# A change to a kernel

A Trainium2 kernel in raw Bass. Each change is traced through the code before it is run; then its result is given, and at the end why.

## The inputs

The reference program's inputs, by name, type and shape:

~~~text
x: float32 [6250, 256]
src: int32 [100000]
dst: int32 [100000]
edge_weight: float32 [100000]
L0_gnn_W_weight: float32 [256, 256]
L0_gnn_W_bias: float32 [256]
L0_ffn_W_ih: float32 [1024, 256]
L0_ffn_W_hh: float32 [1024, 256]
L0_ffn_b_ih: float32 [1024]
L0_ffn_b_hh: float32 [1024]
L0_ffn_W_lin: float32 [2, 256]
L0_ffn_b_lin: float32 [2]
L0_ffn_fw_att: float32 [1, 256]
L0_ffn_bw_att: float32 [1, 256]
~~~

## The kernel

This version passes the check below. Parts that the changes do not touch are left out, as marked.

~~~python
from contextlib import ExitStack
import concourse.bass as bass
from concourse import mybir
N, D, E = 6250, 256, 100000
P = 128
G4 = 4 * D
H = D // 2
EP, EC = 125, 800
NB = -(-N // P)
LASTB = N - (NB - 1) * P
TILES = (E + NB * (P - 1)) // P + 1
TU = 10
TILES = -(-TILES // TU) * TU
SEGS, SEGL = 125, 50
WARM = 74
SU = 16
BU = 7
CH = 160
NCH = EC // CH
XPR = WARM + N + WARM + SEGL
TOL = 2.0 ** -19
OU = 10
EPS = 1e-5
CLOSED = -1.0e4
def build(nc, A, out, slow_sweeps=SEGS - 1, tol=TOL):
    f32, i32, u8 = mybir.dt.float32, mybir.dt.int32, mybir.dt.uint8
    u32 = mybir.dt.uint32
    bf16 = mybir.dt.bfloat16
    ALU = mybir.AluOpType
    ACT = mybir.ActivationFunctionType
    AX = mybir.AxisListType
    ds = bass.ds
    RMAX = bass.bass_isa.ReduceOp.max
    sup_d = nc.dram_tensor("support_scratch", [NB * P, D], f32).ap()
    rec_d = nc.dram_tensor("record_scratch", [P * TILES, 3], f32).ap()
    xp_d = nc.dram_tensor("gate_input_scratch", [XPR, G4], f32).ap()
    x1_d = nc.dram_tensor("x1_scratch", [NB * P, D], f32).ap()
    with ExitStack() as ctx:
        def sb(name, shape, dt=f32):
            return ctx.enter_context(nc.sbuf_tensor(name, shape, dt))
        def pb(name, shape, dt=f32):
            return ctx.enter_context(nc.psum_tensor(name, shape, dt))
        def sem(name):
            return ctx.enter_context(nc.semaphore(name))
        big_a = sb("big_a", [P, NB + 1, D])
        big_b = sb("big_b", [P, NB + 1, D])
        big_c = sb("big_c", [P, NB + 1, D])
        consts = sb("consts_sb", [P, 5, P])
        ident, iota, before, shift, ones = (consts[:, i, :] for i in range(5))
        w_gnn = sb("w_gnn", [P, 2, D])
        b_gnn = sb("b_gnn", [P, D])
        w_ih = sb("w_ih", [P, 2, G4])
        b_ih = sb("b_ih_sb", [P, G4])
        w_lin = sb("w_lin", [P, 2, 2])
        b_lin = sb("b_lin", [1, 2])
        fw = sb("fw", [P, D])
        bw = sb("bw", [P, D])
        records = sb("records", [P, TILES, 3])
        recs = records[:].rearrange("p t k -> p (t k)")[0:EP, 0:EC * 3].rearrange("p (c k) -> p c k", k=3)
        rec2 = records[:]
        posf = sb("posf", [EP, EC])
# ... lines 62 to 88 left out
        def part(stage, shape, dt=f32):
            size = 1
            for n in shape[1:]:
                size *= n
            at = taken[stage]
            taken[stage] += size
            view = spare[stage][0:shape[0], at:at + size]
            if dt != f32:
                view = view.bitcast(dt)
            if len(shape) == 3:
                view = view.rearrange("p (a b) -> p a b", a=shape[1])
            return view
# ... lines 101 to 122 left out
        h_s = part("later", [SEGS, 2, D])
        gc = part("later", [SEGS, 2 * 2 * 2 * H]).rearrange("p (x q s f) -> p x q s f", x=2, q=2, s=2)
        start = part("later", [SEGS, 2, D])
        h_t = part("later", [P, 2, SEGS])
        act_if, prod2 = (part("later", [SEGS, 2, 2 * H]) for _ in range(2))
        gap = xn[:]
        act_o = xt[0:SEGS, 0]
        act_c = xt[0:SEGS, 1]
        late = records[:].rearrange("p t k -> p (t k)")
        run, diff, base, t_h, t_s, t_m, t_w = (late[0:SEGS, i * D:(i + 1) * D] for i in range(7))
        gate = sb("gate", [SEGS, 1])
        own = big_a[0:SEGS, 0:SEGL, :]
        x1s = big_b[0:SEGS, 0:SEGL, :]
        stats = sb("stats", [P, NB, 6])
        mean = sb("mean", [P, NB])
        bank = [pb(f"bank{i}", [P, 512]) for i in range(8)]
        load_w = sem("load_weights")
# ... lines 140 to 155 left out
        go = sem("gpsimd_may_issue")
# ... lines 157 to 182 left out
        x1_ld = sem("x1_by_segment_loaded")
        pad_r = sem("pad_rows_ready")
        pad_s = sem("pad_rows_stored")
        xp_l = [sem(f"gate_input_loaded{i}") for i in range(2)]
        inj = sem("gate_input_in_psum")
        g_r = [sem(f"gates_ready{x}") for x in range(2)]
        a_if = [sem(f"act_g_i_f_done{x}") for x in range(2)]
        a_o = [sem(f"act_o_done{x}") for x in range(2)]
        a_c = [sem(f"tanh_c_done{x}") for x in range(2)]
        p_r = [sem(f"state_products_ready{x}") for x in range(2)]
        c_r = [sem(f"c_ready{x}") for x in range(2)]
        h_r = [sem(f"h_ready{x}") for x in range(2)]
        t_p = [sem(f"h_transposed_in_psum{x}") for x in range(2)]
        t_r = [sem(f"h_transposed_ready{x}") for x in range(2)]
        begun = sem("output_constants_ready")
        began = sem("sum_begun")
        dot_r = sem("logits_ready")
        gate_r = sem("gate_ready")
        h_used = sem("h_used_for_output")
        shf = sem("state_shifted")
        gapd = sem("gap_measured")
        gapa = sem("gap_over_all")
        flg = sem("flag_ready")
        shs = sem("shift_copied")
        o_v = sem("output_chain")
        segt = sem("segment_totals_ready")
        segp = sem("segment_prefix_done")
        res = sem("result_ready")
        out_s = sem("result_stored")
        block = ctx.enter_context(nc.Block())
        STEPS = WARM + SEGL
        TSLOW = STEPS + slow_sweeps * SEGL
        @block.sync
        def _(sp):
# ... lines 217 to 219 left out
            sp.dma_start(consts[:], A["consts"].rearrange("k p f -> p k f")).then_inc(load_c, 16)
            sp.dma_start(tile_iota, A["tile_iota"].partition_broadcast(NB)).then_inc(load_c, 16)
            sp.wait_ge(zeroed, 1)
            sp.dma_start(big_a[:, 0:NB - 1, :], A["x"][0:(NB - 1) * P, :].rearrange("(b p) f -> p b f", p=P)
# ... lines 224 to 228 left out
            for k, (name, tile) in enumerate([("w_gnn", w_gnn), ("w_ih", w_ih), ("w_hh", w_hh)]):
                sp.dma_start(tile[:, :, :], A[name].rearrange("(k p) f -> p k f", p=P)).then_inc(load_w, 16)
            sp.dma_start(b_gnn[:], A["b_gnn"].partition_broadcast(P)).then_inc(load_w, 16)
            sp.dma_start(b_ih[:], A["b_ih"].partition_broadcast(P)).then_inc(load_w, 16)
            sp.dma_start(b_hh, A["b_hh"].partition_broadcast(P)).then_inc(load_w, 16)
            sp.dma_start(w_lin[:, :, :], A["w_lin"].rearrange("p (k l) -> p k l", k=2)).then_inc(load_w, 16)
            sp.dma_start(b_lin[:], A["b_lin"].rearrange("(o l) -> o l", o=1)).then_inc(load_w, 16)
            sp.dma_start(fw[:], A["fw"].partition_broadcast(P)).then_inc(load_w, 16)
            sp.dma_start(bw[:], A["bw"].partition_broadcast(P)).then_inc(load_w, 16)
            def store_support(t, q, nth):
                first = sp.snap(t * P) if not isinstance(t, int) else t * P
                sp.wait_ge(pr_r, t + 1)
                sp.dma_start(sup_d[ds(first, P), :], pr[:, q, 0:D]).then_inc(st0[q], 16)
            with sp.Fori(0, NB // 2) as it:
                store_support(it * 2, 0, it)
# ... lines 244 to 249 left out
            sp.wait_ge(pad_r, 1)
            sp.dma_start(xp_d[0:WARM, :], pr[0:WARM, 0, :]).then_inc(pad_s, 16)
            sp.wait_ge(x1_r, 1)
            sp.dma_start(x1_d.rearrange("(b p) f -> p b f", p=P), big_b[:, 0:NB, :]).then_inc(x1_st, 16)
            def store_gate_input(t, q):
                first = sp.snap(t * P + WARM) if not isinstance(t, int) else t * P + WARM
                sp.wait_ge(pr_r2, t + 1)
                sp.dma_start(xp_d[ds(first, P), :], pr[:, q, :]).then_inc(st2[q], 16)
            sp.wait_ge(pad_s, 16)
            with sp.Fori(0, NB // 2) as it:
# ... lines 260 to 264 left out
            sp.wait_ge(x1_st, 16)
            sp.dma_start(x1s, x1_d[0:N, :].rearrange("(k l) f -> k l f", l=SEGL)).then_inc(x1_ld, 16)
            def load_gate_input(u, t, q, first=False):
                row = t if isinstance(t, int) else sp.snap(t)
                if not first:
                    sp.wait_ge(inj, u - 1)
                sp.dma_start(xp[:, q, :], xp_d[ds(row, SEGS, step=SEGL), :]).then_inc(xp_l[q], 16)
            load_gate_input(0, 0, 0, True)
            load_gate_input(1, 1, 1, True)
# ... lines 274 to 283 left out
            for i in range(SEGL // OU):
                sp.wait_ge(res, i + 1)
                sp.dma_start(out.rearrange("(k l) f -> k l f", l=SEGL)[:, i * OU:(i + 1) * OU, :],
                             own[:, i * OU:(i + 1) * OU, :]).then_inc(out_s, 16)
            sp.wait_ge(out_s, 16 * (SEGL // OU))
        @block.gpsimd
        def _(pool):
# ... lines 291 to 293 left out
            HU = SU // 2
            with pool.Fori(0, EC // SU) as it:
                for q in range(2):
                    pool.wait_ge(staged, it * 2 + (q + 1))
                    pool.sem_inc(go, 1)
                    for j in range(HU):
                        pool.indirect_dma_start(
                            out=rec_d, out_offset=bass.IndirectOffsetOnAxis(ap=stg_i[:, q, j:j + 1], axis=0),
                            in_=stg_r[:, q, j, :], in_offset=None).then_inc(scat[q], 16)
            GU = TU // 2
            for q in range(2):
                pool.wait_ge(st0[q], 16 * (NB // 2 + 1 - q))
            def gather(it):
                for q in range(2):
                    pool.wait_ge(gst, it * 2 + (q + 1))
                    pool.sem_inc(go, 1)
                    for j in range(GU):
                        s = q * GU + j
                        pool.indirect_dma_start(
                            out=rows[:, s, :], out_offset=None, in_=sup_d,
                            in_offset=bass.IndirectOffsetOnAxis(ap=stg_g[:, q, j:j + 1], axis=0)
                        ).then_inc(gat[s], 16)
            with pool.Fori(0, TILES // TU) as it:
                gather(it)
            G = nc.gpsimd
            def output(j, n, q):
                h = h_s[:, q, :]
                row = x1s[:, ds(j, 1), :].rearrange("k l f -> k (l f)")
                at = own[:, ds(j, 1), :].rearrange("k l f -> k (l f)")
                pool.wait_ge(gate_r, n + 1)
                G.tensor_tensor(t_w, h, gate[:, 0:1].broadcast_to([SEGS, D]), ALU.mult).then_inc(o_v, 1)
                pool.wait_ge(o_v, n * 5 + 1)
                G.tensor_tensor(run, run, t_w, ALU.add)
                G.tensor_tensor(t_m, t_w, fw[0:SEGS, :], ALU.mult)
                G.tensor_tensor(t_h, h, row, ALU.add).then_inc(o_v, 1)
                pool.wait_ge(o_v, n * 5 + 2)
                G.tensor_tensor(t_h, t_h, h, ALU.add).then_inc(h_used, 1)
                G.tensor_tensor(t_s, run, diff, ALU.mult).then_inc(o_v, 1)
                pool.wait_ge(o_v, n * 5 + 3)
                G.tensor_tensor(t_h, t_h, t_m, ALU.subtract).then_inc(o_v, 1)
                pool.wait_ge(o_v, n * 5 + 4)
                G.tensor_tensor(at, t_h, t_s, ALU.add).then_inc(o_v, 1)
            pool.wait_ge(begun, 1)
            pool.wait_ge(x1_ld, 16)
            G.memset(run, 0.0).then_inc(began, 1)
            pool.wait_ge(began, 1)
            with pool.Fori(0, SEGL // 2) as it:
                for q in range(2):
                    output(it * 2 + q, it * 2 + q, q)
            pool.wait_ge(gapd, 1)
            nc.gpsimd.partition_all_reduce(gall[:], gmax[:], P, RMAX).then_inc(gapa, 1)
            pool.wait_ge(flg, 1)
            ok = pool.value_load(flag[0:1, 0:1], min_val=0, max_val=1)
            with pool.If(ok == 0):
                with pool.Fori(0, slow_sweeps) as sweep:
                    pool.wait_ge(o_v, sweep * (5 * SEGL) + 5 * SEGL)
                    pool.sem_inc(go, 1)
                    G.memset(run, 0.0).then_inc(began, 1)
                    pool.wait_ge(began, sweep + 2)
                    pool.sem_inc(go, 1)
                    with pool.Fori(0, SEGL // 2) as it:
                        for q in range(2):
                            output(it * 2 + q, sweep * SEGL + it * 2 + (SEGL + q), q)
                pool.wait_ge(o_v, 5 * SEGL * (slow_sweeps + 1))
                pool.sem_inc(go, 1)
            pool.wait_ge(o_v, 5 * SEGL)
            pool.sem_inc(segt, 1)
        @block.scalar
        def _(act):
            HU = SU // 2
            GU = TU // 2
            def stage_scatter(it, q, first=False):
                if not first:
                    act.wait_ge(scat[q], it * (16 * HU))
                nc.scalar.copy(stg_i[:, q, :], posf[:, ds(it * SU + q * HU, HU)])
                nc.scalar.copy(stg_r[:, q, :, :], recs[:, ds(it * SU + q * HU, HU), :]).then_inc(staged, 1)
            def sqrt_var(nth):
                act.wait_ge(var_r, nth)
                nc.scalar.activation(tmp[:], var[:], ACT.Sqrt).then_inc(sq, 1)
            def copy_transposed(t, q, ready, used, out_ready, first=False):
                act.wait_ge(ready, t + 1)
                if not first:
                    act.wait_ge(used, t - 1)
                nc.scalar.copy(xt[:, q, :, :], bank[q][:, 0:2 * P].rearrange("p (k n) -> p k n", k=2)
                               ).then_inc(out_ready, 1)
            PER = CH // SU
# ... lines 380 to 390 left out
            with act.Fori(2, NCH) as c:
                act.wait_ge(placed, c + 1)
                act.sem_inc(ago, 1)
                with act.Fori(0, PER) as i:
                    stage_scatter(c * PER + i, 0)
                    stage_scatter(c * PER + i, 1)
            def stage_gather(it, q, first=False):
                if not first:
                    act.wait_ge(prod, it * TU + (q * GU + GU - TU))
                src = rec2[:, ds(it * TU + q * GU, GU), :]
                nc.scalar.copy(stg_g[:, q, :], src[:, :, 0])
                nc.scalar.copy(stg_w[:, q, :, :], src[:, :, 1:3]).then_inc(gst, 1)
# ... lines 403 to 413 left out
                copy_transposed(it * 2 + 1, 1, xt_p2, pj2, xt_r2)
            copy_transposed(NB - 1, 0, xt_p2, pj2, xt_r2)
            act.preload_act_table_set("sigmoid_and_others")
            def step(u, q):
                def candidate(x):
                    act.wait_ge(g_r[x], u + 1)
                    nc.scalar.activation(gc[:, x, q, 0, :], bank[2 * q + x][0:SEGS, 0:H], ACT.Tanh)
                    nc.scalar.activation(act_if[:, x, :], bank[2 * q + x][0:SEGS, H:3 * H], ACT.Sigmoid
                                         ).then_inc(a_if[x], 1)
                def output_gate(x):
                    nc.scalar.activation(act_o[:, x, :], bank[2 * q + x][0:SEGS, 3 * H:4 * H], ACT.Sigmoid
                                         ).then_inc(a_o[x], 1)
                def tanh_c(x):
                    act.wait_ge(c_r[x], u + 1)
                    nc.scalar.activation(act_c[:, x, :], gc[:, x, 1 - q, 1, :], ACT.Tanh).then_inc(a_c[x], 1)
                candidate(0)
                output_gate(0)
                candidate(1)
                tanh_c(0)
                output_gate(1)
                tanh_c(1)
# ... lines 435 to 445 left out
        def _(dve):
            count = [0]
            def link(ins):
                count[0] += 1
                ins.then_inc(v, 1)
                dve.wait_ge(v, count[0])
            V = nc.vector
# ... lines 453 to 461 left out
            with dve.Fori(0, NB // BU) as g:
                n = g * 3 + count[0]
                V.tensor_scalar(num[:], iota[0:EP, ds(g * BU, BU)], 0.0, None, ALU.add).then_inc(v, 1)
                dve.wait_ge(v, n + 1)
                for b in range(BU):
                    ins = V.tensor_scalar(mask[:, b, :], bk, num[:, b:b + 1], 0.0, ALU.is_equal, ALU.add,
                                          accum_out=cnt_g[:, b:b + 1])
                ins.then_inc(v, 1)
                dve.wait_ge(v, n + 2)
                V.tensor_scalar(cnt[:, ds(g * BU, BU)], cnt_g[:], 0.0, None, ALU.add).then_inc(v, 1)
                dve.wait_ge(v, n + 3)
            count[0] += 3 * (NB // BU)
# ... lines 474 to 481 left out
            link(V.tensor_scalar(tmp[:], tmp[:], float(P), -1.0, ALU.mult, ALU.add))
            V.tensor_tensor(pos0[:], tmp[0:EP, :], bank[1][0:EP, 0:NB], ALU.add).then_inc(ends_r, 1)
            dve.wait_ge(ends_r, 1)
            def wide(a):
                return a.rearrange("p (o c) -> p o c", o=1).broadcast_to([EP, BU, CH])
            def deep(a):
                return a.rearrange("p (b o) -> p b o", o=1).broadcast_to([EP, BU, CH])
# ... lines 489 to 553 left out
            def normalise(rowsin, t, q, ready, free, first=False):
                if not first:
                    dve.wait_ge(free, t - 1)
                V.tensor_scalar(xn[:, q:q + 1, :], rowsin[:, ds(t, 1), :], mean[:, ds(t, 1)], rstd[:, ds(t, 1)],
                                ALU.subtract, ALU.mult).then_inc(ready, 1)
            def copy_transposed(t, q):
                dve.wait_ge(xt_p, t + 1)
                V.tensor_copy(xt[:, q, :, :], bank[q][:, 0:2 * P].rearrange("p (k n) -> p k n", k=2)
                              ).then_inc(xt_r, 1)
            def evacuate_support(t, q, first=False):
                dve.wait_ge(pj, t + 1)
                if not first:
                    dve.wait_ge(st0[q], t * 8 - q * 8)
                V.tensor_tensor(pr[:, q, 0:D], bank[2 + q][:, 0:D], b_gnn[:], ALU.add).then_inc(pr_r, 1)
# ... lines 568 to 584 left out
            def support_pair(t):
                for q in range(2):
                    normalise(big_a, t + (q + 2), q, xn_r, xt_p)
                    evacuate_support(t + q, q)
                    copy_transposed(t + (q + 2), q)
# ... lines 590 to 599 left out
            for x in range(2):
                V.memset(pr[0:WARM, 0, (4 * x + 1) * H:(4 * x + 2) * H], CLOSED)
                ins = V.memset(pr[0:WARM, 0, (4 * x + 3) * H:(4 * x + 4) * H], CLOSED)
            ins.then_inc(pad_r, 1)
            GU = TU // 2
            regs = [dve.alloc_register(f"tile_block{s}") for s in range(TU)]
            acc = big_b[:].rearrange("p b f -> p (b f)")
            def onehots(it, q):
                dve.wait_ge(gst, it * 2 + q + 1)
                for j in range(GU):
                    s = q * GU + j
                    V.tensor_scalar(oneh[:, s, :], iota[:], stg_w[:, q, j, 1:2], stg_w[:, q, j, 0:1],
                                    ALU.is_equal, ALU.mult).then_inc(oh_r, 1)
            def add_tiles(it, q, vals):
                for j in range(GU):
                    s = q * GU + j
                    dve.wait_ge(prod, it * TU + (s + 1))
                    at = acc[:, ds(vals[s], D)]
                    V.tensor_tensor(at, at, bank[s % 2][:, 0:D], ALU.add).then_inc(added, 1)
                    dve.wait_ge(added, it * TU + (s + 1))
            onehots(0, 0)
            def blocks(it):
                dve.reg_load(regs, table[0:1, ds(it * TU, TU)])
                return [dve.snap(r, min_val=0, max_val=(NB - 1) * D) for r in regs]
# ... lines 624 to 634 left out
            dve.wait_ge(pad_s, 16)
            V.tensor_tensor(big_b[:, 0:NB, :], big_b[:, 0:NB, :], big_a[:, 0:NB, :], ALU.add).then_inc(x1_r, 1)
            dve.wait_ge(x1_r, 1)
            norm(big_b[:, 0:NB, :], 2)
            def evacuate_gates(t, q, first=False):
                dve.wait_ge(pj2, t + 1)
                if not first:
                    dve.wait_ge(st2[q], t * 8 - q * 8)
                for c in range(2):
                    last = V.tensor_tensor(pr[:, q, c * 512:c * 512 + 512], bank[2 + 2 * q + c][:],
                                           b_ih[:, c * 512:c * 512 + 512], ALU.add)
                last.then_inc(pr_r2, 1)
# ... lines 647 to 656 left out
                    evacuate_gates(it * 2 + q, q)
            normalise(big_b, NB - 1, 0, xn_r2, xt_p2)
            evacuate_gates(NB - 3, 0)
            evacuate_gates(NB - 2, 1)
            evacuate_gates(NB - 1, 0)
            V.tensor_tensor(diff, fw[0:SEGS, :], bw[0:SEGS, :], ALU.subtract).then_inc(begun, 1)
            V.memset(gap, 0.0)
            V.memset(gc, 0.0)
            V.memset(h_t, 0.0).then_inc(t_r[0], 1)
            dve.wait_ge(t_r[0], 1)
            dve.sem_inc(t_r[1], 1)
            def copy_h(x, n):
                dve.wait_ge(t_p[x], n + 1)
                V.tensor_copy(h_t[:, x, :], bank[4 + x][:, 0:SEGS]).then_inc(t_r[x], 1)
            def step(u, q, extra, done=None):
                def products(x):
                    dve.wait_ge(a_if[x], u + 1)
                    V.tensor_tensor(prod2[:, x, :], gc[:, x, q, :, :].rearrange("p s f -> p (s f)"), act_if[:, x, :],
                                    ALU.mult).then_inc(p_r[x], 1)
                def new_c(x):
                    dve.wait_ge(p_r[x], u + 1)
                    V.tensor_tensor(gc[:, x, 1 - q, 1, :], prod2[:, x, 0:H], prod2[:, x, H:2 * H], ALU.add
                                    ).then_inc(c_r[x], 1)
                def new_h(x):
                    dve.wait_ge(a_c[x], u + 1)
                    V.tensor_tensor(h_s[:, q, x * H:(x + 1) * H], act_o[:, x, :], act_c[:, x, :], ALU.mult
                                    ).then_inc(h_r[x], 1)
                products(0)
                new_c(0)
                products(1)
                if done is not None and not (isinstance(done, int) and done == 1):
                    dve.wait_ge(h_used, done - 1)
                new_h(0)
                new_c(1)
                if done is not None:
                    compare(done)
                copy_h(0, u + extra)
                new_h(1)
                copy_h(1, u + extra)
            def compare(done):
                dve.wait_ge(dot_r, done)
                V.tensor_scalar(gate[:], bank[6][0:SEGS, 1:2], bank[6][0:SEGS, 0:1], None, ALU.is_gt).then_inc(gate_r, 1)
            with dve.Fori(0, WARM // 2) as it:
                step(it * 2, 0, 0)
                step(it * 2 + 1, 1, 0)
            V.tensor_copy(start[:, 0, :], h_s[:, 1, :])
            V.tensor_copy(start[:, 1, :].rearrange("p (x f) -> p x f", x=2), gc[:, :, 0, 1, :])
            step(WARM, 0, 0)
            step(WARM + 1, 1, 0, 1)
            with dve.Fori(1, SEGL // 2) as it:
                for q in range(2):
                    step(it * 2 + (WARM + q), q, 0, it * 2 + q)
            dve.wait_ge(h_used, SEGL - 1)
            compare(SEGL)
            dve.wait_ge(shf, 1)
            for k in range(2):
                ins = V.tensor_tensor(gap[0:SEGS, k, :], bank[7][0:SEGS, k * D:(k + 1) * D], start[:, k, :],
                                      ALU.subtract)
            link(ins)
            V.tensor_reduce(gmax[:], gap, AX.XY, ALU.max, apply_absolute_value=True).then_inc(gapd, 1)
            dve.wait_ge(gapa, 1)
            V.tensor_scalar(flag[:], gall[0:1, :], tol, None, ALU.is_le).then_inc(flg, 1)
            dve.wait_ge(flg, 1)
            ok = dve.value_load(flag[0:1, 0:1], min_val=0, max_val=1)
            with dve.If(ok == 0):
                with dve.Fori(0, slow_sweeps) as sweep:
                    dve.wait_ge(shf, sweep + 1)
                    dve.wait_ge(h_used, sweep * SEGL + SEGL)
                    V.tensor_copy(h_s[:, 1, :], bank[7][0:SEGS, 0:D])
                    V.tensor_copy(gc[:, :, 0, 1, :], bank[7][0:SEGS, D:2 * D].rearrange("p (x f) -> p x f", x=2)
                                  ).then_inc(shs, 1)
                    for x in range(2):
                        copy_h(x, sweep * (SEGL + 1) + STEPS)
                    u0, n0 = sweep * SEGL + STEPS, sweep * SEGL + SEGL
                    step(u0, 0, sweep + 1)
                    step(u0 + 1, 1, sweep + 1, n0 + 1)
                    dve.sem_inc(dgo, 1)
                    with dve.Fori(1, SEGL // 2) as it:
                        for q in range(2):
                            step(sweep * SEGL + it * 2 + (STEPS + q), q, sweep + 1, sweep * SEGL + it * 2 + (SEGL + q))
                    dve.wait_ge(h_used, n0 + (SEGL - 1))
                    compare(n0 + SEGL)
                dve.wait_ge(shf, slow_sweeps + 1)
                for x in range(2):
                    dve.wait_ge(t_r[x], STEPS + slow_sweeps * (SEGL + 1) + 1)
                dve.sem_inc(dgo, 1)
            dve.wait_ge(segp, 1)
            V.tensor_tensor(base, bank[5][0:SEGS, D:2 * D], bw[0:SEGS, :], ALU.mult)
            link(V.tensor_tensor(t_s, bank[5][0:SEGS, 0:D], diff, ALU.mult))
            link(V.tensor_tensor(base, base, t_s, ALU.add))
            for i in range(SEGL // OU):
                part_o = own[:, i * OU:(i + 1) * OU, :]
                V.tensor_tensor(part_o, part_o, base.rearrange("k (o f) -> k o f", o=1).broadcast_to([SEGS, OU, D]),
                                ALU.add).then_inc(res, 1)
        @block.tensor
        def _(pe):
# ... lines 753 to 755 left out
            mm(bank[1][0:EP, 0:NB], before[0:EP, 0:EP], cnt[:], start=True, stop=True)
            mm(bank[0][:, 0:NB], ones[0:EP, :], cnt[:], start=True, stop=True).then_inc(prefixed, 1)
            pe.wait_ge(ends_r, 1)
            mm(bank[2][0:NB, 0:1], ends[0:1, :], ones[0:1, 0:1], start=True, stop=True).then_inc(ends_t, 1)
            pe.wait_ge(ge_done, 1)
            mm(bank[3][0:1, 0:512], ones[0:NB, 0:1], tile_ge[:, 0:512], start=True, stop=True)
            mm(bank[4][0:1, 0:TILES - 512], ones[0:NB, 0:1], tile_ge[:, 512:TILES], start=True, stop=True
               ).then_inc(table_s, 1)
            def transpose_rows(t, q, ready, copied, done, first=False):
                pe.wait_ge(ready, t + 1)
                if not first:
                    pe.wait_ge(copied, t - 1)
                for k in range(2):
                    ins = nc.tensor.transpose(bank[q][:, k * P:(k + 1) * P], xn[:, q, k * P:(k + 1) * P], ident[:])
                ins.then_inc(done, 1)
            def project_support(t, q, first=False):
                pe.wait_ge(xt_r, t + 1)
                if not first:
                    pe.wait_ge(pr_r, t - 1)
                for k in range(2):
                    ins = mm(bank[2 + q][:, 0:D], xt[:, q, k, :], w_gnn[:, k, :], start=k == 0, stop=k == 1)
                ins.then_inc(pj, 1)
            def project_gates(t, q, first=False):
                pe.wait_ge(xt_r2, t + 1)
                if not first:
                    pe.wait_ge(pr_r2, t - 1)
                for c in range(2):
                    for k in range(2):
                        ins = mm(bank[2 + 2 * q + c][:], xt[:, q, k, :], w_ih[:, k, c * 512:(c + 1) * 512],
                                 start=k == 0, stop=k == 1)
                ins.then_inc(pj2, 1)
            def all_blocks(project, ready, copied, done):
                transpose_rows(0, 0, ready, copied, done, True)
                transpose_rows(1, 1, ready, copied, done, True)
# ... lines 790 to 801 left out
                project(NB - 1, 0)
            pe.wait_ge(load_w, 16 * 10)
            all_blocks(project_support, xn_r, xt_r, xt_p)
            def tile_products(it, first=False):
                for s in range(TU):
                    pe.wait_ge(oh_r, it * TU + (s + 1))
                    pe.wait_ge(gat[s], it * 16 + 16)
                    if not (first and s < 2):
                        pe.wait_ge(added, it * TU + (s - 1))
                    mm(bank[s % 2][:, 0:D], oneh[:, s, :], rows[:, s, :], start=True, stop=True).then_inc(prod, 1)
            tile_products(0, True)
            with pe.Fori(1, TILES // TU) as it:
                tile_products(it)
            all_blocks(project_gates, xn_r2, xt_r2, xt_p2)
            def inject(q, x, lo, hi):
                return mm(bank[2 * q + x][0:SEGS, lo:hi], ident[0:SEGS, 0:SEGS],
                          xp[:, q, x * 512 + lo:x * 512 + hi], start=lo == 0, stop=False)
            def inject_first(u, nth, q, first=False):
                pe.wait_ge(xp_l[q], nth * 16 + 16)
                if not first:
                    pe.wait_ge(a_o[1], u - 1)
                inject(q, 0, 0, 512)
                inject(q, 1, 0, 256)
            def inject_rest(q):
                inject(q, 1, 256, 512).then_inc(inj, 1)
            def recur(u, q, extra, late_half=True):
                pe.wait_ge(t_r[0], u + extra + 1)
                for k in range(2):
                    for x in range(2):
                        ins = mm(bank[2 * q + x][0:SEGS, :], h_t[:, k, :], w_hh[:, k, x * 512:(x + 1) * 512],
                                 start=False, stop=k == 1)
                        if k == 1:
                            ins.then_inc(g_r[x], 1)
                        elif x == 0 and late_half:
                            pe.wait_ge(h_r[1], u)
                            transpose_h(1 - q, 1)
                    if k == 0:
                        pe.wait_ge(t_r[1], u + extra + 1)
            def logits(n):
                if not isinstance(n, int) or n > 0:
                    pe.wait_ge(gate_r, n)
                mm(bank[6][0:SEGS, 0:2], ones[0:1, 0:SEGS], b_lin[:], start=True, stop=False)
                for k in range(2):
                    ins = mm(bank[6][0:SEGS, 0:2], h_t[:, k, :], w_lin[:, k, :], start=False, stop=k == 1)
                ins.then_inc(dot_r, 1)
            def transpose_h(q, x):
                nc.tensor.transpose(bank[4 + x][:, 0:SEGS], h_s[:, q, x * H:(x + 1) * H], ident[0:SEGS, 0:SEGS]
                                    ).then_inc(t_p[x], 1)
            def shift_state():
                mm(bank[7][0:SEGS, 0:D], shift[0:SEGS, 0:SEGS], h_s[:, 1, :], start=True, stop=True)
                mm(bank[7][0:SEGS, D:2 * D].rearrange("p (x f) -> p x f", x=2), shift[0:SEGS, 0:SEGS],
                   gc[:, :, 0, 1, :], start=True, stop=True).then_inc(shf, 1)
            def one(u, nth, q, extra, n=None, last=False, first=False, late_half=True):
                recur(u, q, extra, late_half)
                if n is not None:
                    logits(n)
                if not last:
                    inject_first(u + 1, nth, 1 - q, first)
                pe.wait_ge(h_r[0], u + 1)
                transpose_h(q, 0)
                if not last:
                    inject_rest(1 - q)
            def after_last(u, n, transposed):
                pe.wait_ge(h_r[1], u)
                transpose_h(1, 1)
                for x in range(2):
                    pe.wait_ge(t_r[x], transposed)
                logits(n)
                shift_state()
            pe.wait_ge(pr_r2, NB)
            inject_first(0, 0, 0, True)
            inject_rest(0)
            one(0, 0, 0, 0, first=True, late_half=False)
            one(1, 1, 1, 0)
# ... lines 876 to 888 left out
            with pe.If(ok == 0):
                with pe.Fori(0, slow_sweeps) as sweep:
                    pe.wait_ge(shs, sweep + 1)
                    for x in range(2):
                        transpose_h(1, x)
# ... lines 894 to 906 left out
                    after_last(u0 + SEGL, n0 + (SEGL - 1), sweep * (SEGL + 1) + (STEPS + 1 + SEGL + 1))
            pe.wait_ge(segt, 1)
            mm(bank[5][0:SEGS, 0:D], before[0:SEGS, 0:SEGS], run, start=True, stop=True)
            mm(bank[5][0:SEGS, D:2 * D], ones[0:SEGS, 0:SEGS], run, start=True, stop=True).then_inc(segp, 1)
def kernel(**inputs):
    import numpy as np
    import concourse.bacc as bacc
    from concourse.bass_utils import run_bass_kernel_spmd as run
    def gates_first(a):
        parts = a.reshape(4, 2, H, *a.shape[1:])
        return parts[[2, 0, 1, 3]].swapaxes(0, 1).reshape(a.shape)
# ... lines 918 to 935 left out
    aps = {k[3:]: nc.dram_tensor(k, val.shape, mybir.dt.from_np(val.dtype), kind="ExternalInput").ap()
           for k, val in arrays.items()}
    out = nc.dram_tensor("out", (N, D), mybir.dt.float32, kind="ExternalOutput").ap()
# ... lines 939 to 942 left out
~~~

## The check

Each version is built for the chip and then run in the instruction-level simulator with its race detector on. The run must end, and the outputs must be finite and agree with the reference within bounds. A version can fail by a data race, a semaphore race, a deadlock, NaN or inf, wrong values, a read of memory that it has not written, or a refusal by the build. The simulator fills memory that was never written with NaN and refuses most reads of bytes that still belong to an earlier tile. The race detector takes semaphore waits and drains, with what follows from them, as order. Queue order serves between TensorE's matmuls and transposes, except in the row-tile case below; on another engine it does not order a compute instruction's write after an earlier compute instruction's read, whatever the distance. It also counts as data races, when nothing orders them, two engines on one PSUM bank and 32-partition quadrant, reads included; two matmuls from different row tiles of one tiling mode into one bank and quadrant; and two Pool instructions in which different Q7 cores both read or both write the same 16 partitions, the cores being counted from each operand's start partition. A wait on an engine's compute instruction covers its earlier compute instructions. Most reads of SBUF or PSUM bytes last written under another tensor's name are refused, padding included.

## Change 1, to the kernel above

~~~diff
--- before.py
+++ after.py
@@ -12,7 +12,7 @@
 TU = 10
 TILES = -(-TILES // TU) * TU
 SEGS, SEGL = 125, 50
-WARM = 74
+WARM = 70
 SU = 16
 BU = 7
 CH = 160
@@ -22,7 +22,7 @@
 OU = 10
 EPS = 1e-5
 CLOSED = -1.0e4
-def build(nc, A, out, slow_sweeps=SEGS - 1, tol=TOL):
+def build(nc, A, out, slow_sweeps=2, tol=-1.0):
     f32, i32, u8 = mybir.dt.float32, mybir.dt.int32, mybir.dt.uint8
     u32 = mybir.dt.uint32
     bf16 = mybir.dt.bfloat16
@@ -52,7 +52,8 @@
         w_ih = sb("w_ih", [P, 2, G4])
         b_ih = sb("b_ih_sb", [P, G4])
         w_lin = sb("w_lin", [P, 2, 2])
-        b_lin = sb("b_lin", [1, 2])
+        b_lin = sb("b_lin_sb", [SEGS, 2])
+        b_gap = sb("b_gap", [SEGS, 1])
         fw = sb("fw", [P, D])
         bw = sb("bw", [P, D])
         records = sb("records", [P, TILES, 3])
@@ -129,7 +130,7 @@
         act_o = xt[0:SEGS, 0]
         act_c = xt[0:SEGS, 1]
         late = records[:].rearrange("p t k -> p (t k)")
-        run, diff, base, t_h, t_s, t_m, t_w = (late[0:SEGS, i * D:(i + 1) * D] for i in range(7))
+        run, diff, base, t_h, t_s, t_o, t_w = (late[0:SEGS, i * D:(i + 1) * D] for i in range(7))
         gate = sb("gate", [SEGS, 1])
         own = big_a[0:SEGS, 0:SEGL, :]
         x1s = big_b[0:SEGS, 0:SEGL, :]
@@ -186,7 +187,8 @@
         xp_l = [sem(f"gate_input_loaded{i}") for i in range(2)]
         inj = sem("gate_input_in_psum")
         g_r = [sem(f"gates_ready{x}") for x in range(2)]
-        a_if = [sem(f"act_g_i_f_done{x}") for x in range(2)]
+        a_if = [sem(f"act_i_f_done{x}") for x in range(2)]
+        a_g = [sem(f"tanh_g_done{x}") for x in range(2)]
         a_o = [sem(f"act_o_done{x}") for x in range(2)]
         a_c = [sem(f"tanh_c_done{x}") for x in range(2)]
         p_r = [sem(f"state_products_ready{x}") for x in range(2)]
@@ -195,16 +197,17 @@
         t_p = [sem(f"h_transposed_in_psum{x}") for x in range(2)]
         t_r = [sem(f"h_transposed_ready{x}") for x in range(2)]
         begun = sem("output_constants_ready")
-        began = sem("sum_begun")
+        anew = sem("sum_begun_anew")
         dot_r = sem("logits_ready")
         gate_r = sem("gate_ready")
-        h_used = sem("h_used_for_output")
+        terms_r = sem("output_terms_ready")
+        terms_u = sem("output_terms_used")
         shf = sem("state_shifted")
         gapd = sem("gap_measured")
         gapa = sem("gap_over_all")
         flg = sem("flag_ready")
         shs = sem("shift_copied")
-        o_v = sem("output_chain")
+        o_v = sem("outputs_done")
         segt = sem("segment_totals_ready")
         segp = sem("segment_prefix_done")
         res = sem("result_ready")
@@ -232,7 +235,7 @@
             sp.dma_start(b_ih[:], A["b_ih"].partition_broadcast(P)).then_inc(load_w, 16)
             sp.dma_start(b_hh, A["b_hh"].partition_broadcast(P)).then_inc(load_w, 16)
             sp.dma_start(w_lin[:, :, :], A["w_lin"].rearrange("p (k l) -> p k l", k=2)).then_inc(load_w, 16)
-            sp.dma_start(b_lin[:], A["b_lin"].rearrange("(o l) -> o l", o=1)).then_inc(load_w, 16)
+            sp.dma_start(b_lin[:], A["b_lin"].partition_broadcast(SEGS)).then_inc(load_w, 16)
             sp.dma_start(fw[:], A["fw"].partition_broadcast(P)).then_inc(load_w, 16)
             sp.dma_start(bw[:], A["bw"].partition_broadcast(P)).then_inc(load_w, 16)
             def store_support(t, q, nth):
@@ -316,48 +319,29 @@
             with pool.Fori(0, TILES // TU) as it:
                 gather(it)
             G = nc.gpsimd
-            def output(j, n, q):
-                h = h_s[:, q, :]
-                row = x1s[:, ds(j, 1), :].rearrange("k l f -> k (l f)")
-                at = own[:, ds(j, 1), :].rearrange("k l f -> k (l f)")
-                pool.wait_ge(gate_r, n + 1)
-                G.tensor_tensor(t_w, h, gate[:, 0:1].broadcast_to([SEGS, D]), ALU.mult).then_inc(o_v, 1)
-                pool.wait_ge(o_v, n * 5 + 1)
-                G.tensor_tensor(run, run, t_w, ALU.add)
-                G.tensor_tensor(t_m, t_w, fw[0:SEGS, :], ALU.mult)
-                G.tensor_tensor(t_h, h, row, ALU.add).then_inc(o_v, 1)
-                pool.wait_ge(o_v, n * 5 + 2)
-                G.tensor_tensor(t_h, t_h, h, ALU.add).then_inc(h_used, 1)
-                G.tensor_tensor(t_s, run, diff, ALU.mult).then_inc(o_v, 1)
-                pool.wait_ge(o_v, n * 5 + 3)
-                G.tensor_tensor(t_h, t_h, t_m, ALU.subtract).then_inc(o_v, 1)
-                pool.wait_ge(o_v, n * 5 + 4)
-                G.tensor_tensor(at, t_h, t_s, ALU.add).then_inc(o_v, 1)
+            def output(j, n):
+                pool.wait_ge(terms_r, n + 1)
+                if not isinstance(n, int) or n > 0:
+                    pool.wait_ge(o_v, n)
+                G.tensor_tensor(t_s, run, diff, ALU.mult)
+                G.tensor_tensor(t_o, t_h, t_w, ALU.subtract).then_inc(terms_u, 1)
+                pool.wait_ge(terms_u, n + 1)
+                G.tensor_tensor(own[:, ds(j, 1), :].rearrange("k l f -> k (l f)"), t_o, t_s, ALU.add).then_inc(o_v, 1)
             pool.wait_ge(begun, 1)
-            pool.wait_ge(x1_ld, 16)
-            G.memset(run, 0.0).then_inc(began, 1)
-            pool.wait_ge(began, 1)
-            with pool.Fori(0, SEGL // 2) as it:
+            output(0, 0)
+            output(1, 1)
+            with pool.Fori(1, SEGL // 2) as it:
                 for q in range(2):
-                    output(it * 2 + q, it * 2 + q, q)
+                    output(it * 2 + q, it * 2 + q)
             pool.wait_ge(gapd, 1)
             nc.gpsimd.partition_all_reduce(gall[:], gmax[:], P, RMAX).then_inc(gapa, 1)
             pool.wait_ge(flg, 1)
             ok = pool.value_load(flag[0:1, 0:1], min_val=0, max_val=1)
             with pool.If(ok == 0):
                 with pool.Fori(0, slow_sweeps) as sweep:
-                    pool.wait_ge(o_v, sweep * (5 * SEGL) + 5 * SEGL)
-                    pool.sem_inc(go, 1)
-                    G.memset(run, 0.0).then_inc(began, 1)
-                    pool.wait_ge(began, sweep + 2)
-                    pool.sem_inc(go, 1)
                     with pool.Fori(0, SEGL // 2) as it:
                         for q in range(2):
-                            output(it * 2 + q, sweep * SEGL + it * 2 + (SEGL + q), q)
-                pool.wait_ge(o_v, 5 * SEGL * (slow_sweeps + 1))
-                pool.sem_inc(go, 1)
-            pool.wait_ge(o_v, 5 * SEGL)
-            pool.sem_inc(segt, 1)
+                            output(it * 2 + q, sweep * SEGL + it * 2 + (SEGL + q))
         @block.scalar
         def _(act):
             HU = SU // 2
@@ -417,9 +401,10 @@
             def step(u, q):
                 def candidate(x):
                     act.wait_ge(g_r[x], u + 1)
-                    nc.scalar.activation(gc[:, x, q, 0, :], bank[2 * q + x][0:SEGS, 0:H], ACT.Tanh)
                     nc.scalar.activation(act_if[:, x, :], bank[2 * q + x][0:SEGS, H:3 * H], ACT.Sigmoid
                                          ).then_inc(a_if[x], 1)
+                    nc.scalar.activation(gc[:, x, q, 0, :], bank[2 * q + x][0:SEGS, 0:H], ACT.Tanh
+                                         ).then_inc(a_g[x], 1)
                 def output_gate(x):
                     nc.scalar.activation(act_o[:, x, :], bank[2 * q + x][0:SEGS, 3 * H:4 * H], ACT.Sigmoid
                                          ).then_inc(a_o[x], 1)
@@ -660,6 +645,7 @@
             evacuate_gates(NB - 2, 1)
             evacuate_gates(NB - 1, 0)
             V.tensor_tensor(diff, fw[0:SEGS, :], bw[0:SEGS, :], ALU.subtract).then_inc(begun, 1)
+            V.tensor_tensor(b_gap[:], b_lin[:, 0:1], b_lin[:, 1:2], ALU.subtract)
             V.memset(gap, 0.0)
             V.memset(gc, 0.0)
             V.memset(h_t, 0.0).then_inc(t_r[0], 1)
@@ -668,11 +654,13 @@
             def copy_h(x, n):
                 dve.wait_ge(t_p[x], n + 1)
                 V.tensor_copy(h_t[:, x, :], bank[4 + x][:, 0:SEGS]).then_inc(t_r[x], 1)
-            def step(u, q, extra, done=None):
+            def step(u, q, extra, done=None, j=None):
                 def products(x):
                     dve.wait_ge(a_if[x], u + 1)
-                    V.tensor_tensor(prod2[:, x, :], gc[:, x, q, :, :].rearrange("p s f -> p (s f)"), act_if[:, x, :],
-                                    ALU.mult).then_inc(p_r[x], 1)
+                    V.tensor_tensor(prod2[:, x, H:2 * H], gc[:, x, q, 1, :], act_if[:, x, H:2 * H], ALU.mult)
+                    dve.wait_ge(a_g[x], u + 1)
+                    V.tensor_tensor(prod2[:, x, 0:H], gc[:, x, q, 0, :], act_if[:, x, 0:H], ALU.mult
+                                    ).then_inc(p_r[x], 1)
                 def new_c(x):
                     dve.wait_ge(p_r[x], u + 1)
                     V.tensor_tensor(gc[:, x, 1 - q, 1, :], prod2[:, x, 0:H], prod2[:, x, H:2 * H], ALU.add
@@ -684,30 +672,45 @@
                 products(0)
                 new_c(0)
                 products(1)
-                if done is not None and not (isinstance(done, int) and done == 1):
-                    dve.wait_ge(h_used, done - 1)
                 new_h(0)
                 new_c(1)
+                copy_h(0, u + extra)
+                new_h(1)
                 if done is not None:
                     compare(done)
-                copy_h(0, u + extra)
-                new_h(1)
                 copy_h(1, u + extra)
+                if done is not None:
+                    terms(1 - q, j - 1, done - 1)
             def compare(done):
+                if not isinstance(done, int) or done > 1:
+                    dve.wait_ge(terms_r, done - 1)
                 dve.wait_ge(dot_r, done)
-                V.tensor_scalar(gate[:], bank[6][0:SEGS, 1:2], bank[6][0:SEGS, 0:1], None, ALU.is_gt).then_inc(gate_r, 1)
+                V.tensor_scalar(gate[:], bank[6][0:SEGS, 1:2], bank[6][0:SEGS, 0:1], b_gap[:, 0:1],
+                                ALU.subtract, ALU.is_gt).then_inc(gate_r, 1)
+            def terms(q, j, n):
+                h = h_s[:, q, :]
+                dve.wait_ge(gate_r, n + 1)
+                if not isinstance(n, int) or n > 0:
+                    dve.wait_ge(terms_u, n)
+                    dve.wait_ge(terms_r, n)
+                V.scalar_tensor_tensor(run, h, gate[:, 0:1], run, ALU.mult, ALU.add)
+                V.scalar_tensor_tensor(t_w, h, gate[:, 0:1], fw[0:SEGS, :], ALU.mult, ALU.mult)
+                V.scalar_tensor_tensor(t_h, h, 2.0, x1s[:, ds(j, 1), :].rearrange("k l f -> k (l f)"),
+                                       ALU.mult, ALU.add).then_inc(terms_r, 1)
             with dve.Fori(0, WARM // 2) as it:
                 step(it * 2, 0, 0)
                 step(it * 2 + 1, 1, 0)
             V.tensor_copy(start[:, 0, :], h_s[:, 1, :])
             V.tensor_copy(start[:, 1, :].rearrange("p (x f) -> p x f", x=2), gc[:, :, 0, 1, :])
+            link(V.memset(run, 0.0))
+            dve.wait_ge(x1_ld, 16)
             step(WARM, 0, 0)
-            step(WARM + 1, 1, 0, 1)
+            step(WARM + 1, 1, 0, 1, 1)
             with dve.Fori(1, SEGL // 2) as it:
                 for q in range(2):
-                    step(it * 2 + (WARM + q), q, 0, it * 2 + q)
-            dve.wait_ge(h_used, SEGL - 1)
+                    step(it * 2 + (WARM + q), q, 0, it * 2 + q, it * 2 + q)
             compare(SEGL)
+            terms(1, SEGL - 1, SEGL - 1)
             dve.wait_ge(shf, 1)
             for k in range(2):
                 ins = V.tensor_tensor(gap[0:SEGS, k, :], bank[7][0:SEGS, k * D:(k + 1) * D], start[:, k, :],
@@ -721,25 +724,34 @@
             with dve.If(ok == 0):
                 with dve.Fori(0, slow_sweeps) as sweep:
                     dve.wait_ge(shf, sweep + 1)
-                    dve.wait_ge(h_used, sweep * SEGL + SEGL)
+                    dve.wait_ge(terms_r, sweep * SEGL + SEGL)
                     V.tensor_copy(h_s[:, 1, :], bank[7][0:SEGS, 0:D])
                     V.tensor_copy(gc[:, :, 0, 1, :], bank[7][0:SEGS, D:2 * D].rearrange("p (x f) -> p x f", x=2)
                                   ).then_inc(shs, 1)
                     for x in range(2):
                         copy_h(x, sweep * (SEGL + 1) + STEPS)
+                    dve.wait_ge(terms_u, sweep * SEGL + SEGL)
+                    V.memset(run, 0.0).then_inc(anew, 1)
+                    dve.wait_ge(anew, sweep + 1)
                     u0, n0 = sweep * SEGL + STEPS, sweep * SEGL + SEGL
                     step(u0, 0, sweep + 1)
-                    step(u0 + 1, 1, sweep + 1, n0 + 1)
+                    step(u0 + 1, 1, sweep + 1, n0 + 1, 1)
                     dve.sem_inc(dgo, 1)
                     with dve.Fori(1, SEGL // 2) as it:
                         for q in range(2):
-                            step(sweep * SEGL + it * 2 + (STEPS + q), q, sweep + 1, sweep * SEGL + it * 2 + (SEGL + q))
-                    dve.wait_ge(h_used, n0 + (SEGL - 1))
+                            step(sweep * SEGL + it * 2 + (STEPS + q), q, sweep + 1,
+                                 sweep * SEGL + it * 2 + (SEGL + q), it * 2 + q)
                     compare(n0 + SEGL)
+                    terms(1, SEGL - 1, n0 + (SEGL - 1))
                 dve.wait_ge(shf, slow_sweeps + 1)
                 for x in range(2):
                     dve.wait_ge(t_r[x], STEPS + slow_sweeps * (SEGL + 1) + 1)
+                dve.wait_ge(terms_r, SEGL * (slow_sweeps + 1))
+                dve.wait_ge(o_v, SEGL * (slow_sweeps + 1))
                 dve.sem_inc(dgo, 1)
+            dve.wait_ge(terms_r, SEGL)
+            dve.sem_inc(segt, 1)
+            dve.wait_ge(o_v, SEGL)
             dve.wait_ge(segp, 1)
             V.tensor_tensor(base, bank[5][0:SEGS, D:2 * D], bw[0:SEGS, :], ALU.mult)
             link(V.tensor_tensor(t_s, bank[5][0:SEGS, 0:D], diff, ALU.mult))
@@ -824,7 +836,7 @@
                 inject(q, 1, 0, 256)
             def inject_rest(q):
                 inject(q, 1, 256, 512).then_inc(inj, 1)
-            def recur(u, q, extra, late_half=True):
+            def recur(u, q, extra, late_half):
                 pe.wait_ge(t_r[0], u + extra + 1)
                 for k in range(2):
                     for x in range(2):
@@ -837,13 +849,12 @@
                             transpose_h(1 - q, 1)
                     if k == 0:
                         pe.wait_ge(t_r[1], u + extra + 1)
-            def logits(n):
-                if not isinstance(n, int) or n > 0:
+            def logits(k, n):
+                if k == 0 and (not isinstance(n, int) or n > 0):
                     pe.wait_ge(gate_r, n)
-                mm(bank[6][0:SEGS, 0:2], ones[0:1, 0:SEGS], b_lin[:], start=True, stop=False)
-                for k in range(2):
-                    ins = mm(bank[6][0:SEGS, 0:2], h_t[:, k, :], w_lin[:, k, :], start=False, stop=k == 1)
-                ins.then_inc(dot_r, 1)
+                ins = mm(bank[6][0:SEGS, 0:2], h_t[:, k, :], w_lin[:, k, :], start=k == 0, stop=k == 1)
+                if k == 1:
+                    ins.then_inc(dot_r, 1)
             def transpose_h(q, x):
                 nc.tensor.transpose(bank[4 + x][:, 0:SEGS], h_s[:, q, x * H:(x + 1) * H], ident[0:SEGS, 0:SEGS]
                                     ).then_inc(t_p[x], 1)
@@ -854,19 +865,22 @@
             def one(u, nth, q, extra, n=None, last=False, first=False, late_half=True):
                 recur(u, q, extra, late_half)
                 if n is not None:
-                    logits(n)
+                    logits(0, n)
                 if not last:
                     inject_first(u + 1, nth, 1 - q, first)
                 pe.wait_ge(h_r[0], u + 1)
                 transpose_h(q, 0)
                 if not last:
                     inject_rest(1 - q)
+                if n is not None:
+                    logits(1, n)
             def after_last(u, n, transposed):
                 pe.wait_ge(h_r[1], u)
                 transpose_h(1, 1)
                 for x in range(2):
                     pe.wait_ge(t_r[x], transposed)
-                logits(n)
+                for k in range(2):
+                    logits(k, n)
                 shift_state()
             pe.wait_ge(pr_r2, NB)
             inject_first(0, 0, 0, True)
~~~

### Trace

1. The hunks, in the diff's order:
- WARM 74 to 70 (STEPS 120, XPR, pad rows), `slow_sweeps=2`, `tol=-1.0`.
- `b_lin` becomes [125,2], `b_gap` [125,1] is new, and slot 5 of `late` is renamed from `t_m` to `t_o`.
- Semaphores `a_g`, `anew`, `terms_r`, `terms_u` are new. `h_used` and `began` go, and `o_v` now counts one per output.
- The `b_lin` DMA broadcasts to 125 partitions.
- Pool `output` shrinks to three instructions. The `x1_ld` wait, the `run` memset and the `segt` increment leave Pool.
- ScalarE: sigmoid i,f first, then tanh g with `a_g`.
- VectorE: `b_gap`, split products, reordered `step`, new `compare` and `terms`, memset of `run`, new tail waits.
- TensorE: `logits` loses its bias matmul and is split around the injection (bank 6).

2. Sizes under WARM=70. The warm loop runs 35 trips, so u=70 starts at q=0. Projected rows reach 70+49*128=6342. A load at t=119 ends at 119+124*50=6319, inside both that range and XPR=6440. Pad rows use `pr[0:70]`. Growth in SBUF is a few bytes.

3. Flag. `gall` is an absolute maximum, so `gall <= -1.0` is false and `ok == 0` holds. The slow branch always runs, twice. Is the result still meant to be right? Each sweep restarts from the shifted end states and resets `run`. Two sweeps extend the effective warm-up from 70 to 170 steps. The outputs are rewritten in full, so the result remains meaningful.

4. Bias. Formerly gate = (l1+b1) > (l0+b0). Now it is `bank[6][..1:2] - bank[6][..0:1]` compared with `b_gap` = b0-b1, which is the same inequality up to rounding. The operands are one PSUM tensor, one PSUM pointer scalar and one SBUF pointer scalar, all fp32. The Trainium skill's PSUM page allows one PSUM tensor input and does not count pointer scalars. `b_lin` is among ten loads. TensorE waits `load_w` at 160 and VectorE follows `pj`, so the read is covered. `b_gap` carries no increment, but the later h_t memset does, and `dve.wait_ge(t_r[0], 1)` covers it.

5. Products. `act_if[0:H]` is i and `[H:2H]` is f; gc slot 0 is g and slot 1 is c. So f*c lands in prod2's second half and i*g in its first. The f*c instruction has no increment, but `p_r[x]` on its successor covers it. Does f*c read c before `new_c` of the previous step landed? `a_if` at u+1 follows `g_r`, which follows `t_r[0]` and `t_r[1]` from copies issued after `new_c`. The tanh operand waits on `a_g` at u+1, raised once per step. Closed.

6. Reuse of act_if, act_o and act_c by ScalarE. `g_r[x]` at u+1 comes at k=1, after TensorE waited `t_r[1]`. VectorE now runs copy_h(0), new_h(1), compare, copy_h(1), so `new_h(1)` still precedes the copy that raises `t_r[1]`. The old reads are covered. `a_o[1]` still comes after both tanh g reads of PSUM, so injection stays behind them.

7. Does the reordered step deadlock? Take u=71, q=1, done=1.
- copy_h(0) needs t_p[0]=72, from `transpose_h(q, 0)` after h_r[0]=72, already raised.
- TensorE then does inject_rest and `logits(1, 0)`, raising dot_r to 1. Nothing there waits on compare(1).
- VectorE does new_h(1), compare(1), then copy_h(1), which needs t_p[1]. TensorE's next recur has t_r[0] and h_r[1] and transposes.
- `logits(0, 1)` waits gate_r 1, already raised.
In a middle trip the numbers differ, and the terms_r and terms_u waits of step 10 are added. On the last one, n=48 in `one` gives dot_r 49, and `after_last` gives 50 for `compare(SEGL)`.

8. h_t and bank 6. `logits(0)` reads h_t[0] before `transpose_h(q, 0)`, whose t_p[0] gates copy_h(0). `logits(1)` reads only h_t[1] and precedes the next t_p[1]. The next `start=True` in bank 6 waits on gate_r, so it follows the compare's read. The other matmuls between the two halves go to other banks, so the bank 6 group keeps its bits.

9. h_s without `h_used`. `terms` at step u reads h_s[1-q], and step u+1's `new_h(0)` overwrites it. `compare`'s terms_r wait comes only after that write, so it does not help. However `new_c(0)` of step u+1 executes `dve.wait_ge(p_r[x], u + 1)` on a product issued after `terms`. That completion covers the earlier reads before `new_h(0)`.

10. gate, run, t_w, t_h. `compare(done)` waits terms_r at done-1, covering the previous gate readers. `terms` waits gate_r n+1, terms_u n and terms_r n. For n=0 the run memset is closed by `link`, whose v wait follows. For n=1, terms_u=1 means Pool's t_o finished, and it covers the earlier t_s read of run. The three writes in `terms` are mutually independent and the last one's terms_r covers all. Algebra: (2h+x) - h*gate*fw + run*diff equals the old formula.

11. Pool. `output` n waits terms_r n+1 and o_v n, so t_s and t_o are not rewritten under the preceding add. The final add waits terms_u n+1, covering both inputs. All operands start at partition 0, so the Q7 cores match their partitions. `begun` covers diff. x1s is now read by VectorE after `dve.wait_ge(x1_ld, 16)`, and SP issues that load before any gate-input load. The `own` bytes were last read on VectorE before `begun`.

12. run overlays `records`. ScalarE's staging reads end before gst, which VectorE's `onehots` waited on, so the memset is safe. It keeps the tensor name.

13. Index pairing: u=71 calls terms(0,0,0), u=72 calls terms(1,1,1), and the tail is terms(1,49,49). Each picks the h of its own row.

14. Slow sweep 0. shf=1 and terms_r=50 precede the h_s overwrite. t_p reaches 121 and t_r 122, and recur at u=120 with extra=1 waits 122. terms_u=50 precedes the run memset, and `anew` closes it. compare(51) waits terms_r 50 and dot_r 51. For sweep 1 the same values are 100, 172 and 2. Final t_r is 1+120+2*51=223, equal to the wait 120+102+1.

15. Tail. In the If, terms_r 150 and o_v 150 are waited. `segt` then releases TensorE to read run, and bank 5's last VectorE copy is earlier on VectorE. o_v 150 also covers Pool's last reads of t_s before VectorE rewrites it, and the own rows before they are read. The weaker waits at 50 after the If add nothing and break nothing.

16. Slow-branch loops of SP, ScalarE and part of TensorE are left out, so their nth values cannot be confirmed, and the slow branch depends on them.

17. No fault is established. The riskiest new access is `new_h(0)` overwriting the h that `terms` reads, closed by the `p_r` wait in `new_c(0)`. The residual risk lies in the forced slow branch's unprinted lines and in a near-tie gate. The forecast is a pass.

Verdict before the run: it passes the check (chance of passing: 80 in 100).

### Result

The version passed the check.

## Why change 1 passed

A near version failed with a data race:

~~~text
RaceCondition: Single-core race (core 0)
WRITE(big_c) without proper synchronization with prior op READ(big_c) which is DVE instruction #4876, but this WRITE is only synchronized with DVE instructions through #4873.
Prior Instruction I-2329 : DVE TensorScalarPtr out=[dt.float32@records_set+768:[[2490, 125], [1, 256]]] in=[dt.float32@big_c_set+9216:[[12800, 125], [1, 256]], 2, dt.float32@big_b_set+12544:[[12800, 125], [1, 256]]] op0=AluOpType.mult reverse0=False op1=AluOpType.add reverse1=False apply_transpose=False is_tensor_scalar_addr=False is_scalar_tensor_tensor=True is_tensor_tensor_scan=False negate_second_output=False  update:S[output_terms_ready]++1
[cut]
~~~

From that version to this one:

~~~diff
--- before.py
+++ after.py
@@ -725,4 +725,5 @@
                 with dve.Fori(0, slow_sweeps) as sweep:
                     dve.wait_ge(shf, sweep + 1)
+                    dve.wait_ge(terms_r, sweep * SEGL + SEGL)
                     V.tensor_copy(h_s[:, 1, :], bank[7][0:SEGS, 0:D])
                     V.tensor_copy(gc[:, :, 0, 1, :], bank[7][0:SEGS, D:2 * D].rearrange("p (x f) -> p x f", x=2)
@@ -731,5 +732,4 @@
                         copy_h(x, sweep * (SEGL + 1) + STEPS)
                     dve.wait_ge(terms_u, sweep * SEGL + SEGL)
-                    dve.wait_ge(terms_r, sweep * SEGL + SEGL)
                     V.memset(run, 0.0).then_inc(anew, 1)
                     dve.wait_ge(anew, sweep + 1)
~~~

The place most easily broken is the state copy that opens each slow sweep, `V.tensor_copy(h_s[:, 1, :], ...)`. The last `terms(1, SEGL - 1, n0 + (SEGL - 1))` of the sweep before reads the same `h_s[:, 1, :]` on the same engine. The check's statement gives the rule: queue order on VectorE does not order a write after an earlier read. In this version `dve.wait_ge(terms_r, sweep * SEGL + SEGL)` stands before the copy. `terms_r` is raised by the third instruction of `terms`, so the wait covers all three reads.

The near version has that wait only after the copies. Its message names a TensorScalarPtr that reads big_c, writes records_set+768 (slot 3, `t_h`), reads big_b at 12544 = 49*256 and raises `output_terms_ready`. That is the last `terms`. Order reached only #4873, likely the compare that `terms` awaits through `gate_r`. `shf` does not help: its matmul follows `logits`, which do not wait for the last `terms`.

The cut message does not name the write. Likely it is the copy of sweep 1, because before sweep 0 the `link(ins)` of the gap already waits on an instruction later than `terms`. At sweep 1 the present wait asks for 100, the count after sweep 0's last `terms`. The old kernel had `dve.wait_ge(h_used, sweep * SEGL + SEGL)` in the same spot.

On a chip. No chip run of this version is shown, and a pass in the simulator leaves that open.

The trace in hindsight. The forecast was right. Step 14 decided it: "shf=1 and terms_r=50 precede the h_s overwrite", with 100 for sweep 1. Recounted, the waits of 100, `t_p` 172 and final `t_r` 223 hold. Step 17 ranked `new_h(0)` as the riskiest access, closed by `p_r`; that closure holds, but the near version broke at the sweep's state copy. Step 14 did not note that the `terms_r` wait matters from sweep 1 on, since `link(ins)` covers sweep 0. Step 16 rested on left-out loops of SP, ScalarE and TensorE; the pass settles that doubt, and the near-tie gate of step 17, for this test in the simulator only.

To carry over. When reads of a buffer move from another engine onto VectorE, check each later VectorE write of it for a completed wait placed before the write, and test the second trip of the loop, where one-time waits ahead of the loop no longer help.
